# Start of the expert (MoE) stage on the tensor and scalar engines: first expert folded into the chunk loop, routing-weight copy placed ahead of it

A Trainium2 kernel in raw Bass, reviewed for correctness before it was run.

## The reference

~~~python
import numpy as np
import jax
import jax.numpy as jnp
def _softmax(x, axis=-1):
    return jax.nn.softmax(x, axis=axis)
def _gelu(x):
    return jax.nn.gelu(x, approximate=True)
def _silu(x):
    return jax.nn.silu(x)
def _sigmoid(x):
    return jax.nn.sigmoid(x)
def _layernorm(x, axis=-1, eps=1e-05):
    m = jnp.mean(x, axis=axis, keepdims=True)
    v = jnp.var(x, axis=axis, keepdims=True)
    return (x - m) / jnp.sqrt(v + eps)
def _scatter_add(tgt, idx, src, axis=0):
    return tgt.at[idx].add(src)
def _segment_sum(src, seg, n):
    return jax.ops.segment_sum(src, seg, n)
kernel_name = 'mk_metaformer_d1_conv_nhwc256_r4_6f48cd'
def setup_inputs(seed: int=0):
    np.random.seed(seed)
    _w = jnp.asarray
    def _rec_inputs():
        import jax
        import jax.numpy as jnp
        _gk = jax.random.key(seed)
        x = -0.0003929 + 0.9999 * jax.random.normal(jax.random.fold_in(_gk, 1), (2, 128, 16, 64), jnp.float32)
        return x
    x = _rec_inputs()
    def _L0_conv_setup():
        import jax, jax.numpy as jnp
        import numpy as np
        H = 64
        NL = 6
        N = 16
        DCONV = 4
        DIN = 128
        HEADS = 8
        P = 16
        CONVD = DIN + 2 * N
        PROJ = 2 * DIN + 2 * N + HEADS
        def rmsnorm(x, w, eps=1e-06):
            return x * jax.lax.rsqrt(jnp.mean(x * x, axis=-1, keepdims=True) + eps) * w
        def mamba2(x, Win, conv_w, conv_b, dt_bias, A_log, D, gnorm, Wout):
            b, l, _ = x.shape
            zxbcdt = x @ Win
            z = zxbcdt[..., :DIN]
            xBC = zxbcdt[..., DIN:DIN + CONVD]
            dt = zxbcdt[..., DIN + CONVD:]
            xp = jnp.pad(xBC, ((0, 0), (DCONV - 1, 0), (0, 0)))
            xc = conv_b + sum((xp[:, k:k + l, :] * conv_w[k] for k in range(DCONV)))
            xBC = jax.nn.silu(xc)
            xs = xBC[..., :DIN]
            B = xBC[..., DIN:DIN + N]
            C = xBC[..., DIN + N:]
            dt = jax.nn.softplus(dt + dt_bias)
            dA = jnp.exp(dt * -jnp.exp(A_log))
            xh = xs.reshape(b, l, HEADS, P)
            xdt = xh * dt[..., None]
            def step(h, inp):
                dA_t, xdt_t, B_t, C_t = inp
                h = dA_t[:, :, None, None] * h + xdt_t[..., None] * B_t[:, None, None, :]
                return (h, jnp.einsum('bhpn,bn->bhp', h, C_t))
            h0 = jnp.zeros((b, HEADS, P, N), x.dtype)
            _, ys = jax.lax.scan(step, h0, (jnp.swapaxes(dA, 0, 1), jnp.swapaxes(xdt, 0, 1), jnp.swapaxes(B, 0, 1), jnp.swapaxes(C, 0, 1)))
            y = jnp.swapaxes(ys, 0, 1) + D[None, None, :, None] * xh
            y = y.reshape(b, l, DIN) * jax.nn.silu(z)
            return rmsnorm(y, gnorm) @ Wout
        def dual_path(x, t_norm, t_Win, t_cw, t_cb, t_dtb, t_Alog, t_D, t_gn, t_Wout, b_norm, b_Win, b_cw, b_cb, b_dtb, b_Alog, b_D, b_gn, b_Wout):
            batch, time, bands, hdim = x.shape
            for i in range(NL):
                xt = x.reshape(batch * bands, time, hdim)
                xt = xt + mamba2(rmsnorm(xt, t_norm[i]), t_Win[i], t_cw[i], t_cb[i], t_dtb[i], t_Alog[i], t_D[i], t_gn[i], t_Wout[i])
                x = jnp.swapaxes(xt.reshape(batch, bands, time, hdim), 1, 2)
                xb = x.reshape(batch * time, bands, hdim)
                xb = xb + mamba2(rmsnorm(xb, b_norm[i]), b_Win[i], b_cw[i], b_cb[i], b_dtb[i], b_Alog[i], b_D[i], b_gn[i], b_Wout[i])
                x = xb.reshape(batch, time, bands, hdim)
            return x
        key = jax.random.key(seed)
        ks = jax.random.split(key, 3)
        x = jax.random.normal(ks[0], (2, 128, 16, H), jnp.float32)
        def make_params(k):
            kk = jax.random.split(k, 5)
            g = lambda kx, sh, s: jax.random.normal(kx, sh, jnp.float32) * s
            return dict(norm=jnp.ones((NL, H), jnp.float32), Win=g(kk[0], (NL, H, PROJ), H ** (-0.5)), cw=g(kk[1], (NL, DCONV, CONVD), 0.2), cb=jnp.zeros((NL, CONVD), jnp.float32), dtb=g(kk[2], (NL, HEADS), 0.5), Alog=jnp.log(jnp.abs(g(kk[3], (NL, HEADS), 1.0)) + 0.5), D=jnp.ones((NL, HEADS), jnp.float32), gn=jnp.ones((NL, DIN), jnp.float32), Wout=g(kk[4], (NL, DIN, H), DIN ** (-0.5)))
        tp = make_params(ks[1])
        bp = make_params(ks[2])
        out = {'x': x}
        for name, d in (('t', tp), ('b', bp)):
            for kname, v in d.items():
                out[f'{name}_{kname}'] = v
        return out
    _L0_conv_all = _L0_conv_setup()
    _L0_conv_in = {k: v for k, v in _L0_conv_all.items() if k in ('t_norm', 't_Win', 't_cw', 't_cb', 't_dtb', 't_Alog', 't_D', 't_gn', 't_Wout', 'b_norm', 'b_Win', 'b_cw', 'b_cb', 'b_dtb', 'b_Alog', 'b_D', 'b_gn', 'b_Wout')}
    del _L0_conv_all
    def _L0_ffn_setup():
        import jax, jax.numpy as jnp
        import numpy as np
        D_MODEL = 64
        N_EXPERTS = 16
        HIDDEN = 128
        SCALE = 0.02
        key = jax.random.key(seed)
        ks = jax.random.split(key, 5)
        x = jax.random.normal(ks[0], (4, 2048, D_MODEL), dtype=jnp.float32)
        gate_w = jax.random.normal(ks[1], (D_MODEL, N_EXPERTS), dtype=jnp.float32) * SCALE
        gate_b = jnp.zeros((N_EXPERTS,), dtype=jnp.float32)
        w1 = jax.random.normal(ks[2], (N_EXPERTS, D_MODEL, HIDDEN), dtype=jnp.float32) * SCALE
        w2 = jax.random.normal(ks[3], (N_EXPERTS, D_MODEL, HIDDEN), dtype=jnp.float32) * SCALE
        w3 = jax.random.normal(ks[4], (N_EXPERTS, HIDDEN, D_MODEL), dtype=jnp.float32) * SCALE
        return {'x': x, 'gate_w': gate_w, 'gate_b': gate_b, 'w1': w1, 'w2': w2, 'w3': w3}
    _L0_ffn_all = _L0_ffn_setup()
    _L0_ffn_in = {k: v for k, v in _L0_ffn_all.items() if k in ('gate_w', 'gate_b', 'w1', 'w2', 'w3')}
    del _L0_ffn_all
    return {'x': x, 'L0_conv_t_norm': _L0_conv_in['t_norm'], 'L0_conv_t_Win': _L0_conv_in['t_Win'], 'L0_conv_t_cw': _L0_conv_in['t_cw'], 'L0_conv_t_cb': _L0_conv_in['t_cb'], 'L0_conv_t_dtb': _L0_conv_in['t_dtb'], 'L0_conv_t_Alog': _L0_conv_in['t_Alog'], 'L0_conv_t_D': _L0_conv_in['t_D'], 'L0_conv_t_gn': _L0_conv_in['t_gn'], 'L0_conv_t_Wout': _L0_conv_in['t_Wout'], 'L0_conv_b_norm': _L0_conv_in['b_norm'], 'L0_conv_b_Win': _L0_conv_in['b_Win'], 'L0_conv_b_cw': _L0_conv_in['b_cw'], 'L0_conv_b_cb': _L0_conv_in['b_cb'], 'L0_conv_b_dtb': _L0_conv_in['b_dtb'], 'L0_conv_b_Alog': _L0_conv_in['b_Alog'], 'L0_conv_b_D': _L0_conv_in['b_D'], 'L0_conv_b_gn': _L0_conv_in['b_gn'], 'L0_conv_b_Wout': _L0_conv_in['b_Wout'], 'L0_ffn_gate_w': _L0_ffn_in['gate_w'], 'L0_ffn_gate_b': _L0_ffn_in['gate_b'], 'L0_ffn_w1': _L0_ffn_in['w1'], 'L0_ffn_w2': _L0_ffn_in['w2'], 'L0_ffn_w3': _L0_ffn_in['w3']}
def reference(x, L0_conv_t_norm, L0_conv_t_Win, L0_conv_t_cw, L0_conv_t_cb, L0_conv_t_dtb, L0_conv_t_Alog, L0_conv_t_D, L0_conv_t_gn, L0_conv_t_Wout, L0_conv_b_norm, L0_conv_b_Win, L0_conv_b_cw, L0_conv_b_cb, L0_conv_b_dtb, L0_conv_b_Alog, L0_conv_b_D, L0_conv_b_gn, L0_conv_b_Wout, L0_ffn_gate_w, L0_ffn_gate_b, L0_ffn_w1, L0_ffn_w2, L0_ffn_w3):
    import jax
    import jax.numpy as jnp
    def _L0_conv_ref(x, t_norm, t_Win, t_cw, t_cb, t_dtb, t_Alog, t_D, t_gn, t_Wout, b_norm, b_Win, b_cw, b_cb, b_dtb, b_Alog, b_D, b_gn, b_Wout):
        import jax, jax.numpy as jnp
        import numpy as np
        H = 64
        NL = 6
        N = 16
        DCONV = 4
        DIN = 128
        HEADS = 8
        P = 16
        CONVD = DIN + 2 * N
        PROJ = 2 * DIN + 2 * N + HEADS
        def rmsnorm(x, w, eps=1e-06):
            return x * jax.lax.rsqrt(jnp.mean(x * x, axis=-1, keepdims=True) + eps) * w
        def mamba2(x, Win, conv_w, conv_b, dt_bias, A_log, D, gnorm, Wout):
            b, l, _ = x.shape
            zxbcdt = x @ Win
            z = zxbcdt[..., :DIN]
            xBC = zxbcdt[..., DIN:DIN + CONVD]
            dt = zxbcdt[..., DIN + CONVD:]
            xp = jnp.pad(xBC, ((0, 0), (DCONV - 1, 0), (0, 0)))
            xc = conv_b + sum((xp[:, k:k + l, :] * conv_w[k] for k in range(DCONV)))
            xBC = jax.nn.silu(xc)
            xs = xBC[..., :DIN]
            B = xBC[..., DIN:DIN + N]
            C = xBC[..., DIN + N:]
            dt = jax.nn.softplus(dt + dt_bias)
            dA = jnp.exp(dt * -jnp.exp(A_log))
            xh = xs.reshape(b, l, HEADS, P)
            xdt = xh * dt[..., None]
            def step(h, inp):
                dA_t, xdt_t, B_t, C_t = inp
                h = dA_t[:, :, None, None] * h + xdt_t[..., None] * B_t[:, None, None, :]
                return (h, jnp.einsum('bhpn,bn->bhp', h, C_t))
            h0 = jnp.zeros((b, HEADS, P, N), x.dtype)
            _, ys = jax.lax.scan(step, h0, (jnp.swapaxes(dA, 0, 1), jnp.swapaxes(xdt, 0, 1), jnp.swapaxes(B, 0, 1), jnp.swapaxes(C, 0, 1)))
            y = jnp.swapaxes(ys, 0, 1) + D[None, None, :, None] * xh
            y = y.reshape(b, l, DIN) * jax.nn.silu(z)
            return rmsnorm(y, gnorm) @ Wout
        def dual_path(x, t_norm, t_Win, t_cw, t_cb, t_dtb, t_Alog, t_D, t_gn, t_Wout, b_norm, b_Win, b_cw, b_cb, b_dtb, b_Alog, b_D, b_gn, b_Wout):
            batch, time, bands, hdim = x.shape
            for i in range(NL):
                xt = x.reshape(batch * bands, time, hdim)
                xt = xt + mamba2(rmsnorm(xt, t_norm[i]), t_Win[i], t_cw[i], t_cb[i], t_dtb[i], t_Alog[i], t_D[i], t_gn[i], t_Wout[i])
                x = jnp.swapaxes(xt.reshape(batch, bands, time, hdim), 1, 2)
                xb = x.reshape(batch * time, bands, hdim)
                xb = xb + mamba2(rmsnorm(xb, b_norm[i]), b_Win[i], b_cw[i], b_cb[i], b_dtb[i], b_Alog[i], b_D[i], b_gn[i], b_Wout[i])
                x = xb.reshape(batch, time, bands, hdim)
            return x
        return dual_path(x, t_norm, t_Win, t_cw, t_cb, t_dtb, t_Alog, t_D, t_gn, t_Wout, b_norm, b_Win, b_cw, b_cb, b_dtb, b_Alog, b_D, b_gn, b_Wout)
    def _L0_ffn_ref(x, gate_w, gate_b, w1, w2, w3):
        import jax, jax.numpy as jnp
        import numpy as np
        D_MODEL = 64
        N_EXPERTS = 16
        HIDDEN = 128
        SCALE = 0.02
        n_experts = w1.shape[0]
        logits = jnp.einsum('bsd,de->bse', x, gate_w) + gate_b
        probs = jax.nn.softmax(logits, axis=-1)
        top_probs, top_idx = jax.lax.top_k(probs, 2)
        top_probs = top_probs / jnp.sum(top_probs, axis=-1, keepdims=True)
        dispatch = jnp.sum(jax.nn.one_hot(top_idx, n_experts, dtype=x.dtype) * top_probs[..., None], axis=-2)
        h1 = jnp.einsum('bsd,edh->bseh', x, w1)
        h2 = jnp.einsum('bsd,edh->bseh', x, w2)
        hidden = jax.nn.silu(h1) * h2
        expert_out = jnp.einsum('bseh,eho->bseo', hidden, w3)
        return jnp.einsum('bseo,bse->bso', expert_out, dispatch)
    def _gn(v, G=32, eps=1e-05):
        B_, H_, W_, C_ = v.shape
        g = v.reshape(B_, H_, W_, G, C_ // G)
        m = jnp.mean(g, axis=(1, 2, 4), keepdims=True)
        s = jnp.var(g, axis=(1, 2, 4), keepdims=True)
        return ((g - m) / jnp.sqrt(s + eps)).reshape(v.shape)
    def _ln_c(v, eps=1e-06):
        m = jnp.mean(v, axis=-1, keepdims=True)
        s = jnp.var(v, axis=-1, keepdims=True)
        return (v - m) / jnp.sqrt(s + eps)
    def _ln_t(v, eps=1e-05):
        m = jnp.mean(v, axis=-1, keepdims=True)
        s = jnp.var(v, axis=-1, keepdims=True)
        return (v - m) / jnp.sqrt(s + eps)
    def _to_tokens(v):
        B_, H_, W_, C_ = v.shape
        return v.reshape(B_, H_ * W_, C_)
    def _from_tokens(t, like):
        return t.reshape(like.shape)
    x = x + _L0_conv_ref(_ln_c(x), L0_conv_t_norm, L0_conv_t_Win, L0_conv_t_cw, L0_conv_t_cb, L0_conv_t_dtb, L0_conv_t_Alog, L0_conv_t_D, L0_conv_t_gn, L0_conv_t_Wout, L0_conv_b_norm, L0_conv_b_Win, L0_conv_b_cw, L0_conv_b_cb, L0_conv_b_dtb, L0_conv_b_Alog, L0_conv_b_D, L0_conv_b_gn, L0_conv_b_Wout)
    t = _to_tokens(x)
    t = t + _L0_ffn_ref(_ln_t(t), L0_ffn_gate_w, L0_ffn_gate_b, L0_ffn_w1, L0_ffn_w2, L0_ffn_w3)
    x = _from_tokens(t, x)
    return x
_drawn_inputs = setup_inputs
def setup_inputs(seed=0):
    import zlib
    import numpy as np
    out = dict(_drawn_inputs(seed))
    spreads = {'L0_conv_t_norm': (1.0, 0.2),
     'L0_conv_t_cb': (0.0, 0.1),
     'L0_conv_t_D': (1.0, 0.2),
     'L0_conv_t_gn': (1.0, 0.2),
     'L0_conv_b_norm': (1.0, 0.2),
     'L0_conv_b_cb': (0.0, 0.1),
     'L0_conv_b_D': (1.0, 0.2),
     'L0_conv_b_gn': (1.0, 0.2),
     'L0_ffn_gate_b': (0.0, 0.8)}
    factors = {'L0_ffn_gate_w': 8.0, 'L0_ffn_w1': 8.0, 'L0_ffn_w2': 8.0, 'L0_ffn_w3': 8.0}
    for name, (base, spread) in spreads.items():
        noise = np.random.default_rng([zlib.crc32(name.encode()), seed]).standard_normal(out[name].shape)
        drawn = base * np.exp(spread * noise) if base else spread * noise
        out[name] = jnp.asarray(drawn.astype(out[name].dtype))
    for name, factor in factors.items():
        out[name] = (out[name] * factor).astype(out[name].dtype)
    return out
~~~

## The kernel before

This version passed the check below.

Parts that the change does not touch are left out, as marked.

~~~python
from contextlib import ExitStack
import concourse.bass as bass
from concourse import mybir
ALU = mybir.AluOpType
ACT = mybir.ActivationFunctionType
AX = mybir.AxisListType
F32 = mybir.dt.float32
BF16 = mybir.dt.bfloat16
P = 128
QUAD = 32
NBATCH = 2
C = 64
TOK = 2048
NPAIR = TOK // P
NL = 6
DIN = 128
NST = 16
HEADS = 8
HD = DIN // HEADS
DCONV = 4
CONVD = DIN + 2 * NST
PROJ = 2 * DIN + 2 * NST + HEADS
SEQ = (128, 16)
QS = (P // SEQ[0], P // SEQ[1])
BANDS = 16
E = 16
HID = 128
BH = NBATCH * HEADS
NPART = 3
NBLK = 32
R_ONE = NPART * BH
R_TOP = P - NBLK
R_BLK = R_TOP
FAR = -30000.0
CK = 512
NCK = TOK // CK
W_C0 = 0
W_C1 = W_C0 + CONVD
W_Z = W_C1 + CONVD
W_DT = W_Z + DIN
W_OUT = W_DT + QUAD
W_D = W_OUT + C
W_DTB = W_D + DIN
W_NA = W_DTB + HEADS
W_ALL = W_NA + HEADS
G_COL = CK - P
GROUPS = ((0, 4), (4, 8), (8, 12), (12, 15), (15, 16))
NG = len(GROUPS)
def build(nc, a, out, n_layers=NL):
    with ExitStack() as ctx:
        def sb(name, shape, dt=F32):
            return ctx.enter_context(nc.sbuf_tensor(name, shape, dt))
        def sem(name):
            return ctx.enter_context(nc.semaphore(name))
        bank = [ctx.enter_context(nc.psum_tensor(f"bank{i}", [P, CK], F32)) for i in range(8)]
# ... lines 56 to 128 left out
        CBROWS = NL * CONVD // 16
        names = ("t", "b")
        N_WDMA = 28
        WD_CB = 4
        WD_ALL = 34
        N_FIRST = 7
        N_CONST = 51
        LN_STEPS = 8
        MIX_STEPS = 28
# ... lines 138 to 184 left out
        NSTEP = NBATCH * E
# ... lines 186 to 239 left out
        def _(sp):
# ... lines 241 to 243 left out
            for s, nm in enumerate(names):
                for d in range(2):
                    rows = slice(C * d, C * d + C)
                    sp.dma_start(win_raw[rows, s], a[f"{nm}_Win"].rearrange("l c n -> c l n")).then_inc(s_wld, 16)
                    sp.dma_start(small[rows, s, :, 0:1], a[f"{nm}_norm"].rearrange("l (c o) -> c l o", o=1),
                                 allow_slow_non_contiguous=True).then_inc(s_wld, 16)
                    sp.dma_start(cw_raw[rows, s], a[f"{nm}_cw"][:, d, :].partition_broadcast(C)).then_inc(s_wld, 16)
                    sp.dma_start(cw_raw2[rows, s], a[f"{nm}_cw"][:, 2 + d, :].partition_broadcast(C)).then_inc(s_wld, 16)
                sp.dma_start(small[:, s, :, 1:2], a[f"{nm}_gn"].rearrange("l (c o) -> c l o", o=1),
                                 allow_slow_non_contiguous=True).then_inc(s_wld, 16)
# ... lines 254 to 265 left out
            def weights_in(s, layer):
                sp.dma_start(wcur[s][:], wall[:, bass.ds(layer, 1), s, :].rearrange("p l n -> p (l n)")
                             ).then_inc(s_wcur, 16)
                sp.dma_start(bcur[s][:], ball[:, s, bass.ds(layer, 1), :].rearrange("p l n -> p (l n)")
                             ).then_inc(s_wcur, 16)
            sp.wait_ge(s_wd, WD_ALL)
            sp.wait_ge(s_bld, 16 * 2 * NPART)
            weights_in(0, 0)
            with sp.Fori(0, n_layers) as layer:
                for s in range(2):
# ... lines 276 to 284 left out
                    def target_in(m, u, first):
# ... lines 286 to 288 left out
                        if not first:
                            sp.wait_ge(s_seg, 4 * (NPAIR * g + j - 1))
                        for r in range(NPART):
                            sp.dma_start(target[u][R_ONE + r:R_ONE + r + 1, :, :],
                                         cum_t[BH * r:BH * (r + 1), bass.ds(j, 1), :].rearrange("h o t -> h (o t)")
                                         ).then_inc(s_tg[u], 16)
                    sp.wait_ge(s_h, NG * (g + 1))
# ... lines 296 to 311 left out
            for b in range(2):
                rows = slice(C * b, C * b + C)
                sp.dma_start(w1s[rows], a["w1"].rearrange("e c h -> c e h")).then_inc(s_ew, 16)
                sp.dma_start(w2s[rows], a["w2"].rearrange("e c h -> c e h")).then_inc(s_ew, 16)
                sp.dma_start(gate_w[rows, b, :], a["gate_w"]).then_inc(s_ew, 16)
            sp.wait_ge(s_h, NG * (2 * n_layers + 1))
            sp.dma_start(w3s, a["w3"].rearrange("e h c -> h e c")).then_inc(s_ew, 16)
            sp.dma_start(gate_b[:], a["gate_b"].partition_broadcast(P)).then_inc(s_ew, 16)
            with sp.Fori(0, NCK) as q:
                for b in range(NBATCH):
                    sp.wait_ge(s_acc, q + 1)
                    sp.dma_start(out[b].rearrange("t k c -> (t k) c").rearrange("(j p) c -> p j c", p=P)[
                        :, bass.ds(4 * q, 4), :], x_in[:, bass.ds(4 * q, 4), b, :]).then_inc(s_out, 16)
            sp.wait_ge(s_out, 16 * NBATCH * NCK)
        @block.gpsimd
        def _(pool):
# ... lines 328 to 351 left out
            const(pool.memset(ones3[:], 0.0))
            const(pool.memset(ones3[0:NPART, :], 1.0))
            const(pool.memset(target[0][:], 0.0))
            v = target[0][0:R_TOP]
            for r in range(NPART):
                const(pool.affine_select(out=v, in_=v, compare_op=ALU.not_equal, fill=-1.0, base=-BH * r,
                                         pattern=[[-1, BH], [0, P]], channel_multiplier=1))
            const(pool.memset(cum_t[:], 0.0))
            const(pool.memset(far_rows[:], 0.0))
            v = far_rows[R_BLK:P].rearrange("p (k t) -> p k t", k=NBLK)
# ... lines 362 to 373 left out
            const(pool.memset(parts[:], 0.0))
            const(pool.memset(parts[:, :, R_ONE:R_ONE + NPART], 1.0))
            for s in range(2):
                const(pool.memset(h_pad[s][:], 0.0))
# ... lines 378 to 381 left out
            with pool.Fori(0, n_layers) as layer:
                for s in range(2):
# ... lines 384 to 386 left out
                    def x_dt(m, u, first):
# ... lines 388 to 391 left out
                        for b in range(NBATCH):
                            for r in range(2):
                                ins = pool.tensor_tensor(
                                    out=xdt[u][:, b, :, r, HD * r:HD * (r + 1)],
                                    in0=xbc[u][:, b, 0:DIN].rearrange("p (k r d) -> p k r d", r=2, d=HD)[:, :, r, :],
                                    in1=dt_half[:, bass.ds(BH * j, BH)].rearrange(
                                        "p (b k r) -> p b k r", b=NBATCH, r=2)[:, b, :, r:r + 1]
                                        .to_broadcast([P, HEADS // 2, HD]),
# ... lines 400 to 412 left out
                    def add_x(m, u):
                        n, j = NPAIR * g + 2 * m + u, 2 * m + u
                        pool.wait_ge(s_on, n + 1)
                        o = x_io[1 - s][:].rearrange("p (t v) -> p t v", v=P)[:, bass.ds(j, 1), :]
                        if s == 1:
                            o = o.rearrange("p t (q v) -> p t v q", v=SEQ[1])
                        pool.tensor_tensor(out=o, in0=in_tiles(s, on[u][:]), in1=x_tokens(s, j, 1),
                                           op=ALU.add).then_inc(s_x, 1)
                    def step(m, u, j=None):
                        if j is None or j >= 2:
                            norm(m - 1, u, j is not None and j - 2 < 2)
                        if j is None or j + 1 < NPAIR:
                            x_dt(m + (u + 1) // 2, (u + 1) % 2, j is not None and j + 1 < 2)
                        if j is None or j >= 2:
                            add_x(m - 1, u)
                    for j in range(-1, 4):
# ... lines 429 to 440 left out
            for b in range(NBATCH):
                select(pool.memset(target[b][:], 0.0))
                for r in range(NPART):
                    v = target[b][QUAD * r:QUAD * (r + 1)]
                    select(pool.affine_select(out=v, in_=v, compare_op=ALU.not_equal, fill=1.0, base=-E * b,
                                              pattern=[[-1, E], [0, P]], channel_multiplier=1))
        @block.tensor
        def _(pe):
# ... lines 449 to 461 left out
            with pe.Fori(0, n_layers) as layer:
                for s in range(2):
# ... lines 464 to 467 left out
                    for c in range(NCK):
                        mm = pe.matmul(bank[4][QUAD * c:QUAD * (c + 1), :], w[:, W_DT:W_DT + QUAD],
                                       h_pad[s][:, 4 * c:4 * (c + 1), wide[s] - P:], start=True, stop=True)
                    mm.then_inc(s_dtp, 1)
# ... lines 472 to 499 left out
                    def turn_bc(m, u, first):
# ... lines 501 to 504 left out
                        for k in range(2):
                            for b in range(2):
                                row = QUAD * (2 * k + b)
                                t = pe.matmul(bank[4][row:row + NST, 0:P],
                                              xbc[u][:, b, DIN + NST * k:DIN + NST * (k + 1)], ident[:],
                                              start=True, stop=True)
                        t.then_inc(s_bt, 1)
                    def b_dot_c(m, u):
                        pe.wait_ge(s_btc, 2 * (NPAIR * g + 2 * m + u) + 2)
                        for b in range(2):
                            rows = slice(QUAD * b, QUAD * b + NST)
                            mm = pe.matmul(bank[(4, 0)[b]][:, G_COL:G_COL + P], bt[u][rows, :], ct[u][rows, :],
                                           start=True, stop=True)
                        mm.then_inc(s_g, 1)
                    def decays(m, u, q, first, first_pair=False):
# ... lines 520 to 525 left out
                        if first_pair:
                            if q == 0:
                                pe.wait_ge(s_ct0, g + 1)
                            tile = cum_t[:, 0, :]
                            pe.matmul(o[:], tile, head_neg[:, h0:h0 + 4, :].rearrange("p h t -> p (h t)"),
                                      start=True, stop=False, skip_group_check=True)
# ... lines 532 to 536 left out
                        if q == 0:
                            pe.wait_ge(s_tg[u], 16 * NPART * ((NPAIR // 2 - 1 + u) * g + m + u))
                        tile = cum_t[:, bass.ds(2 * m + u, 1), :].rearrange("p o t -> p (o t)")
                        pe.matmul(o[:], tile, target[u][:, h0:h0 + 4, :].rearrange("p h t -> p (h t)"),
                                  start=True, stop=True).then_inc(s_seg, 1)
                    def mix_states(m, u, first, second):
# ... lines 543 to 548 left out
                        for b in range(2):
# ... lines 550 to 552 left out
                            for r in range(2):
                                for k in range(HEADS // 2):
                                    mm = pe.matmul(bank[5][QUAD * k:QUAD * (k + 1), P * b:P * (b + 1)],
                                                   xdt[u][:, b, k, r, :], em[u][:, b, 2 * k + r, :],
                                                   start=False, stop=(r == 1), skip_group_check=True)
# ... lines 558 to 586 left out
                    def step(m, u, j=None):
                        nxt = (m + (u + 1) // 2, (u + 1) % 2)
                        prv = (m + (u - 1) // 2, (u - 1) % 2)
                        pr2 = (m - 1, u)
                        has_next = j is None or j + 1 < NPAIR
                        here = j is None or 0 <= j < NPAIR
                        pr3 = (m + (u - 3) // 2, (u - 1) % 2)
                        if here:
                            decays(m, u, 0, j == 0, j == 0)
                            decays(m, u, 1, j == 0, j == 0)
                        if j is None or 2 <= j <= NPAIR + 1:
                            project_out(*pr2, j is not None and j - 2 < 1)
                        if has_next:
                            project(*nxt, False)
                        if here:
                            decays(m, u, 2, False, j == 0)
                            decays(m, u, 3, False, j == 0)
                        if j is None or 1 <= j <= NPAIR:
                            mix_states(*prv, j is not None and j - 1 < 1, j is None or j >= 4)
                        if has_next:
                            turn_bc(*nxt, False)
                            project_z(*nxt, False)
                        if j is None or 2 <= j <= NPAIR + 1:
                            spread_r(*pr2)
                        if has_next:
                            b_dot_c(*nxt)
                        if j is None or j >= 3:
                            mean_x(*pr3, j is None or j <= NPAIR)
                    project(0, 0, True)
                    pe.wait_ge(s_dta, g + 1)
                    pe.matmul(bank[5][:, 0:NPAIR * BH], tri[s][:], dta_log[:],
                              start=True, stop=True).then_inc(s_cum, 1)
                    project_z(0, 0, True)
                    turn_bc(0, 0, True)
                    b_dot_c(0, 0)
                    pe.wait_ge(s_lo, g + 1)
                    for i in range(2):
                        ptb = bank[6 + i][:].bitcast(BF16)
                        for k in range(NPAIR // 2):
                            t = pe.transpose(ptb[0:R_TOP, P * k:P * (k + 1)], parts[:, NPAIR // 2 * i + k, :],
                                             identb[:])
                        t.then_inc(s_pt, 1)
                    for j in range(6):
                        step(j // 2, j % 2, j)
                    with pe.Fori(3, NPAIR // 2 - 1) as m:
                        step(m, 0)
                        step(m, 1)
                    for j in range(NPAIR - 2, NPAIR + 3):
                        step(j // 2, j % 2, j)
            pe.wait_ge(s_x, NPAIR * 2 * n_layers)
            to_features(s_bt2, lambda j: x_io[0][:, P * j:P * j + P], 0)
            pe.wait_ge(s_x1, NCK)
            pe.wait_ge(s_ln, 2 * LN_STEPS)
            to_features(s_tp, lambda j: sq[:, P * j:P * j + P], 1)
            pe.wait_ge(s_ew, 16 * 8)
            for j in range(NPAIR):
                if j % 4 == 0:
                    pe.wait_ge(s_x0, NCK + j // 4 + 1)
                mm = pe.matmul(bank[4][:, NBATCH * E * j:NBATCH * E * (j + 1)], x_io[1][:, P * j:P * j + P],
                               gate_w[:].rearrange("p b e -> p (b e)"), start=True, stop=True)
            mm.then_inc(s_gate, 1)
            def hidden_in(q, e, first=False):
                for w, k, used in ((w1s, 0, s_sil), (w2s, 1, s_u)):
                    for b in range(NBATCH):
                        if e >= 1 or not first:
                            pe.wait_ge(used, NSTEP * q + 2 * e + b - 1)
                        rows = slice(C * b, C * b + C)
                        pe.matmul(bank[2 * b + k][:], w[rows, e, :], xq[rows, :],
                                  start=True, stop=True).then_inc((s_h1, s_h2)[k], 1)
            def weight_in(q, e, first=False):
                for b in range(NBATCH):
                    if e >= 1 or not first:
                        pe.wait_ge(s_hid, NSTEP * q + 2 * e + b - 1)
                    pe.matmul(bank[4 + b][:], target[b][0:NPART * QUAD, e, :],
                              cum_t[0:NPART * QUAD, bass.ds(4 * q, 4), :].rearrange("k j t -> k (j t)"),
                              start=True, stop=True).then_inc(s_gb, 1)
            pe.wait_ge(s_xq, 1)
            hidden_in(0, 0, first=True)
            pe.wait_ge(s_mix, MIX_STEPS)
            for i in range(2):
                ptb = bank[6 + i][:].bitcast(BF16)
                for k in range(NPAIR // 2):
                    t = pe.transpose(ptb[0:NPART * QUAD, P * k:P * (k + 1)], parts[:, NPAIR // 2 * i + k, :], identb[:])
                t.then_inc(s_gt, 1)
            pe.wait_ge(s_gc, 2)
            pe.wait_ge(s_sel, NBATCH * (1 + NPART))
            def chunk(q, first=False):
                if not first:
                    pe.wait_ge(s_xq, q + 1)
                for e in range(E):
                    if e >= 1 or not first:
                        hidden_in(q, e, first)
                    weight_in(q, e, first)
                    if e >= 1:
                        expert_out(q, e - 1, first)
                    elif not first:
                        expert_out(q - 1, E - 1, False)
                    if e == 1 and not first:
                        sum_to_tokens(q - 1)
            def expert_out(q, e, first):
                pe.wait_ge(s_hid, NSTEP * q + 2 * e + 2)
                if e == 0 and not first:
                    pe.wait_ge(s_oc2, q)
                for b in range(NBATCH):
                    mm = pe.matmul(bank[6][C * b:C * (b + 1), :], w3s[:, e, :], hidden[e % 2][b],
                                   start=(e == 0), stop=(e == E - 1), skip_group_check=True)
                mm.then_inc(s_eo, 1)
            def sum_to_tokens(q):
                pe.wait_ge(s_oc2, q + 1)
                for t in range(4):
                    tr = pe.transpose(bank[7][:, P * t:P * (t + 1)], moe[:, P * t:P * (t + 1)], ident[:])
                tr.then_inc(s_ot, 1)
            chunk(0, first=True)
            with pe.Fori(1, NCK) as q:
                chunk(q)
            expert_out(NCK - 1, E - 1, False)
            sum_to_tokens(NCK - 1)
        @block.scalar
        def _(act):
            def norm_scalar(k, eps):
                act.wait_ge(s_ln, LN_STEPS * k + 3)
                act.activation(x_io[1][:], sq[:], ACT.Square).then_inc(s_ln, 1)
                act.wait_ge(s_ln, LN_STEPS * k + 5)
                act.activation(stat2[:], stat2[:], ACT.Ln, bias=eps[:], scale=1.0 / C).then_inc(s_ln, 1)
                act.wait_ge(s_ln, LN_STEPS * k + 6)
                act.activation(stat2[:], stat2[:], ACT.Exp, scale=-0.5).then_inc(s_ln, 1)
            act.preload_act_table_set("natural_log_exp_and_others")
            act.wait_ge(s_const, N_FIRST)
            norm_scalar(0, eps6)
            act.wait_ge(s_x0, NCK)
            for c in range(NCK):
                act.activation(sq[:, CK * c:CK * (c + 1)], x_io[0][:, CK * c:CK * (c + 1)],
                               ACT.Square).then_inc(s_sq, 1)
            for c in range(NCK):
                act.wait_ge(s_ms, c + 1)
                act.activation(rstd[:, CK * c:CK * (c + 1)], bank[c][:], ACT.Copy).then_inc(s_mc, 1)
            act.wait_ge(s_mc, NCK)
            for c in range(NG):
# ... lines 725 to 729 left out
            with act.Fori(0, n_layers) as layer:
                for s in range(2):
                    g = 2 * layer + s
                    act.wait_ge(s_dtp, g + 1)
                    act.activation(dtf[:], bank[4][:], ACT.Copy).then_inc(s_dtf, 1)
                    act.wait_ge(s_v, g + 1)
                    act.activation(dta[:], dtv[:], ACT.Abs).then_inc(s_abs, 1)
# ... lines 737 to 755 left out
                    def copy_bc(m, u):
                        act.wait_ge(s_bt, NPAIR * g + 2 * m + u + 1)
                        act.activation(bt[u][:], bank[4][0:2 * QUAD, 0:P], ACT.Copy).then_inc(s_btc, 1)
                        act.activation(ct[u][:], bank[4][2 * QUAD:P, 0:P], ACT.Copy).then_inc(s_btc, 1)
                    def exps(m, u, q, first):
                        n = NPAIR * g + 2 * m + u
# ... lines 762 to 772 left out
                    def add_eps(m, u, first):
                        n = NPAIR * g + 2 * m + u
                        act.wait_ge(s_o, n + 1)
                        if not first:
                            act.wait_ge(s_on, n - 1)
                        act.activation(oc[u][:], bank[6][:, 0:P], ACT.Copy).then_inc(s_oc, 1)
                        act.wait_ge(s_ss, n + 1)
                        if not first:
# ... lines 781 to 788 left out
                    def copy_mean(m, u):
                        n, j = NPAIR * g + 2 * m + u, 2 * m + u
                        act.wait_ge(s_mx, n + 1)
                        act.activation(ms_out(s, j), of_tile(bank[5][:, 2 * P:3 * P]), ACT.Copy).then_inc(s_mc, 1)
                    def log_mean(c):
                        act.wait_ge(s_mc, NCK + NPAIR * g + GROUPS[c][1])
# ... lines 795 to 797 left out
                    def copy_late_sums():
                        act.wait_ge(s_pt, 2 * g + 2)
                        act.activation(cum_t[0:R_TOP, NPAIR // 2:, :].rearrange("p j t -> p (j t)"),
                                       bank[7][:].bitcast(BF16)[0:R_TOP, :], ACT.Copy).then_inc(s_ct2, 1)
                    def step(m, u, j=None):
                        nxt = (m + (u + 1) // 2, (u + 1) % 2)
                        prv = (m + (u - 1) // 2, (u - 1) % 2)
                        pr2 = (m - 1, u)
                        has_next = j is None or j + 1 < NPAIR
                        here = j is None or 0 <= j < NPAIR
                        pr3 = (m + (u - 3) // 2, (u - 1) % 2)
                        if here:
                            exps(m, u, 0, j is not None and j < 2)
                            exps(m, u, 1, j is not None and j < 2)
                        if j == 0:
                            copy_late_sums()
                        if j is None or j >= 4:
                            copy_mean(m + (u - 4) // 2, u)
                        if j is None or 2 <= j <= NPAIR + 1:
                            add_eps(*pr2, j is not None and j - 2 < 2)
                        if has_next:
                            tanh(*nxt, False)
                        if j is None or 3 <= j <= NPAIR + 2:
                            square_x(*pr3, j is not None and j - 3 < 2)
                        if here:
                            exps(m, u, 2, j is not None and j < 2)
                            exps(m, u, 3, j is not None and j < 2)
                        if j == NPAIR - 1:
                            act.preload_act_table_set("natural_log_exp_and_others")
                        if j == NPAIR:
                            log_mean(0)
                            inverse_root(0)
                            log_mean(1)
                        if has_next:
                            copy_bc(*nxt)
                        if j is None or 1 <= j <= NPAIR:
                            squares(*prv, j is not None and j - 1 < 2)
                        if has_next:
                            tanh_z(*nxt, False)
                    tanh(0, 0, True)
                    act.wait_ge(s_cum, g + 1)
                    act.activation(part(0),
                                   bank[5][:, 0:NPAIR * BH].rearrange("p (j k) -> p j k", k=BH),
                                   ACT.Copy).then_inc(s_hi, 1)
                    copy_bc(0, 0)
                    tanh_z(0, 0, True)
                    for j in range(6):
                        step(j // 2, j % 2, j)
                    with act.Fori(3, NPAIR // 2 - 1) as m:
                        step(m, 0)
                        step(m, 1)
                    for j in range(NPAIR - 2, NPAIR + 4):
                        step(j // 2, j % 2, j)
                        if j == NPAIR + 1:
                            log_mean(2)
                            inverse_root(1)
                            inverse_root(2)
                        if j >= NPAIR + 2:
                            log_mean(j - NPAIR + 1)
                            inverse_root(j - NPAIR + 1)
            norm_scalar(1, eps5)
            act.wait_ge(s_mix, 3)
            act.activation(prob, prob, ACT.Exp).then_inc(s_prob, 1)
            act.preload_act_table_set("silu_and_others")
            act.wait_ge(s_x0, 2 * NCK)
            def copy_x(q):
                act.activation(xq, x_io[1][:, bass.ds(CK * q, CK)], ACT.Copy).then_inc(s_xq, 1)
            def copy_sum(q):
                act.wait_ge(s_eo, E * (q + 1))
                act.activation(moe, bank[6][:], ACT.Copy).then_inc(s_oc2, 1)
            def silu(q, e, b, first=False):
                k = NSTEP * q + 2 * e + b
                act.wait_ge(s_h1, k + 1)
                if e >= 1 or not first:
                    act.wait_ge(s_u, k - 1)
                act.activation(sil[b], bank[2 * b][:], ACT.Silu).then_inc(s_sil, 1)
            def chunk(q, first=False, last=False):
                for e in range(1 if first else 0, E):
                    for b in range(NBATCH):
                        silu(q, e, b, first)
                        if e == E - 1 and b == NBATCH - 1 and not last:
                            act.wait_ge(s_h2, NSTEP * (q + 1))
                            copy_x(q + 1)
                    if e == 0 and not first:
                        copy_sum(q - 1)
            copy_x(0)
            silu(0, 0, 0, first=True)
            silu(0, 0, 1, first=True)
            act.wait_ge(s_gt, 1)
            act.activation(cum_t[0:NPART * QUAD, 0:NPAIR // 2, :].rearrange("p j t -> p (j t)"),
                           bank[6][:].bitcast(BF16)[0:NPART * QUAD, :], ACT.Copy).then_inc(s_gc, 1)
            chunk(0, first=True)
            with act.Fori(1, NCK - 1) as q:
                chunk(q)
            chunk(NCK - 1, last=True)
            copy_sum(NCK - 1)
        @block.vector
        def _(dve):
            tm = sq[:].rearrange("p (t c) -> p t c", c=C)
            xi = x_in[:].rearrange("p j b c -> p (j b) c")
            sq2 = x_io[1][:].rearrange("p (t c) -> p t c", c=C)
            def spread(ap, n):
                return ap.rearrange("p (t o) -> p t o", o=1).to_broadcast([P, NPAIR * NBATCH, n])
            def norm_vector(k):
                dve.tensor_reduce(stat[:], xi, AX.X, ALU.add).then_inc(s_ln, 1)
                dve.wait_ge(s_ln, LN_STEPS * k + 1)
                dve.tensor_scalar(stat[:], stat[:], 1.0 / C, None, ALU.mult).then_inc(s_ln, 1)
                dve.wait_ge(s_ln, LN_STEPS * k + 2)
                dve.tensor_tensor(tm, xi, spread(stat[:], C), ALU.subtract).then_inc(s_ln, 1)
                dve.wait_ge(s_ln, LN_STEPS * k + 4)
                dve.tensor_reduce(stat2[:], sq2, AX.X, ALU.add).then_inc(s_ln, 1)
                dve.wait_ge(s_ln, LN_STEPS * k + 7)
                dve.tensor_tensor(tm, tm, spread(stat2[:], C), ALU.mult).then_inc(s_ln, 1)
            def from_banks(k, dst):
                for c in range(NCK):
                    dve.wait_ge(s_tp, NCK * k + c + 1)
                    dve.tensor_copy(dst[:, CK * c:CK * (c + 1)], bank[c][:]).then_inc(s_x0, 1)
            dve.wait_ge(s_ld, 16 * NBATCH)
            norm_vector(0)
            from_banks(0, x_io[0])
            dve.wait_ge(s_wld, 16 * N_WDMA)
            made = [0]
            def link(ins):
                made[0] += 1
                ins.then_inc(s_wd, 1)
                dve.wait_ge(s_wd, made[0])
            link(dve.tensor_copy(cb_part[:, 0, :], cb_raw[:]))
            link(dve.tensor_tensor(cb_rest[:], cb_raw[:], cb_part[:, 0, :], ALU.subtract))
            link(dve.tensor_copy(cb_part[:, 1, :], cb_rest[:]))
            link(dve.tensor_tensor(cb_part[:, 2, :], cb_rest[:], cb_part[:, 1, :], ALU.subtract))
            for s in range(2):
                wn = win_raw[:, s]
                link(dve.tensor_tensor(wn, wn, small[:, s, :, 0:1].to_broadcast([P, NL, PROJ]), ALU.mult))
                link(dve.tensor_tensor(wall[:, 0:NL, s, W_C0:W_C0 + CONVD], wn[:, :, DIN:DIN + CONVD], cw_raw[:, s],
                                       ALU.mult))
                link(dve.tensor_tensor(wall[:, 0:NL, s, W_C1:W_C1 + CONVD], wn[:, :, DIN:DIN + CONVD], cw_raw2[:, s],
# ... lines 934 to 951 left out
            dve.wait_ge(s_const, N_CONST)
            for k, (dst, src) in enumerate(((target[0], far_rows), (cum_t, one_rows))):
                dve.tensor_copy(dst[R_BLK:P], src[R_BLK:P].rearrange("p (o t) -> p o t", o=1).to_broadcast(
                    [NBLK, BH, P])).then_inc(s_tm, 1)
            dve.wait_ge(s_tm, 2)
            dve.tensor_copy(target[1][:], target[0][:]).then_inc(s_tm, 1)
            for c in range(NG):
                x_by_r(dve, 0, c, 0)
            dve.wait_ge(s_tm, 3)
            dve.tensor_copy(head_neg, target[0][:]).then_inc(s_tm, 1)
            dve.tensor_scalar(head_row[0:R_TOP], target[0][0:R_TOP], -1.0, None, ALU.mult).then_inc(s_tm, 1)
            with dve.Fori(0, n_layers) as layer:
                for s in range(2):
# ... lines 965 to 974 left out
                    dve.wait_ge(s_wcur, 32 * (g + 1))
                    cols = bank[4][:].rearrange("p (t k) -> p t k", k=QUAD)[:, :, 0:BH].rearrange(
                        "p t (b h) -> p t b h", h=HEADS)
                    dve.tensor_tensor(heads(dtv), cols, per_head(W_DTB), ALU.add).then_inc(s_v, 1)
# ... lines 979 to 996 left out
                    def gate_z(m, u):
                        n, j = NPAIR * g + 2 * m + u, 2 * m + u
                        dve.wait_ge(s_thz, n + 1)
                        dve.scalar_tensor_tensor(
                            out=z_all[:, bass.ds(j, 1), :, :].rearrange("p o b t -> p (o b t)"),
                            in0=thz[:].rearrange("p b t -> p (b t)"), scalar=1.0, in1=bank[1][:, 0:NBATCH * P],
                            op0=ALU.add, op1=ALU.mult).then_inc(s_z, 1)
# ... lines 1004 to 1018 left out
                    def gate_y(m, u, first):
# ... lines 1020 to 1024 left out
                        dve.tensor_tensor(yg[u][:], bank[5][:, 0:2 * P].rearrange("p (b t) -> p b t", b=2),
                                          z_all[:, bass.ds(j, 1), :, :].rearrange("p o b t -> p (o b) t"),
                                          ALU.mult).then_inc(s_yg, 1)
                    def norm_out(m, u, first):
# ... lines 1029 to 1034 left out
                    def step(m, u, j=None):
                        nxt = (m + (u + 1) // 2, (u + 1) % 2)
                        prv = (m + (u - 1) // 2, (u - 1) % 2)
                        has_next = j is None or j + 1 < NPAIR
                        here = j is None or 0 <= j < NPAIR
                        if here:
                            weigh(m, u, 0)
# ... lines 1042 to 1044 left out
                        if here:
                            weigh(m, u, 2)
                            weigh(m, u, 3)
                        if j is None or 1 <= j <= NPAIR:
                            gate_y(*prv, j is not None and j - 1 < 2)
                        if j is None or j >= 2:
                            norm_out(m - 1, u, j is not None and j - 2 < 2)
                        if has_next:
# ... lines 1053 to 1065 left out
                    early = bank[6][:].bitcast(BF16)[0:R_TOP, :]
                    dve.tensor_copy(cum_t[0:R_TOP, 0, :], early[:, 0:P]).then_inc(s_ct0, 1)
                    dve.tensor_copy(cum_t[0:R_TOP, 1:NPAIR // 2, :].rearrange("p j t -> p (j t)"),
                                    early[:, P:]).then_inc(s_ct, 1)
                    gate_z(0, 0)
# ... lines 1071 to 1122 left out
            def mix_part(i):
                return parts[:, :, QUAD * i:QUAD * (i + 1)]
            mixed(dve.tensor_copy(mix_part(0), mixv))
            mixed(dve.tensor_tensor(left, mixv, mix_part(0), ALU.subtract))
            mixed(dve.tensor_copy(mix_part(1), left))
            mixed(dve.tensor_tensor(mix_part(2), left, mix_part(1), ALU.subtract))
            assert made2[0] == MIX_STEPS
            dve.wait_ge(s_gt, 2)
            dve.tensor_copy(cum_t[0:NPART * QUAD, NPAIR // 2:, :].rearrange("p j t -> p (j t)"),
                            bank[7][:].bitcast(BF16)[0:NPART * QUAD, :]).then_inc(s_gc, 1)
            def add_sum(q):
                dve.wait_ge(s_ot, q + 1)
                v = x_in[:, bass.ds(4 * q, 4), :, :].rearrange("p j b c -> p (j b c)")
                dve.tensor_tensor(v, bank[7][:], v, ALU.add).then_inc(s_acc, 1)
            def chunk(q, first=False):
                for e in range(E):
                    for b in range(NBATCH):
                        k = NSTEP * q + 2 * e + b
                        dve.wait_ge(s_sil, k + 1)
                        dve.wait_ge(s_h2, k + 1)
                        dve.tensor_tensor(act_h[b], sil[b], bank[2 * b + 1][:], ALU.mult).then_inc(s_u, 1)
                        dve.wait_ge(s_gb, k + 1)
                        dve.wait_ge(s_u, k + 1)
                        if e >= 2 or not first:
                            dve.wait_ge(s_eo, E * q + e - 1)
                        dve.tensor_tensor(hidden[e % 2][b], act_h[b], bank[4 + b][:], ALU.mult).then_inc(s_hid, 1)
                    if e == 2 and not first:
                        add_sum(q - 1)
# ... lines 1151 to 1154 left out
_INS = ["x"] + [f"L0_conv_{k}_{n}" for k in ("t", "b")
                for n in ("norm", "Win", "cw", "cb", "dtb", "Alog", "D", "gn", "Wout")] + [
    f"L0_ffn_{n}" for n in ("gate_w", "gate_b", "w1", "w2", "w3")]
def kernel(**inputs):
# ... lines 1159 to 1164 left out
    for name in _INS:
        v = _np.ascontiguousarray(inputs[name])
        arrays[f"in_{name}"] = v
        args[name.replace("L0_conv_", "").replace("L0_ffn_", "")] = nc.dram_tensor(
            f"in_{name}", v.shape, _mybir.dt.from_np(v.dtype), kind="ExternalInput").ap()
    out = nc.dram_tensor("out", inputs["x"].shape, _mybir.dt.from_np(_np.dtype("float32")),
# ... lines 1171 to 1174 left out
~~~

## The change

The version gives every 512-token chunk of the expert stage the same shape. The tensor engine issues both hidden projections and the routing-weight broadcast of an expert from one helper, `experts_in`, and the scalar engine runs all sixteen experts of a chunk in one loop. For chunk 0, the transposed routing weights are first copied into `cum_t` by the scalar and vector engines. Expert 0 then starts inside the ordinary loop, with no special prologue.

~~~diff
--- before.py
+++ after.py
@@ -644,25 +644,8 @@
                     pe.wait_ge(s_x0, NCK + j // 4 + 1)
                 mm = pe.matmul(bank[4][:, NBATCH * E * j:NBATCH * E * (j + 1)], x_io[1][:, P * j:P * j + P],
                                gate_w[:].rearrange("p b e -> p (b e)"), start=True, stop=True)
             mm.then_inc(s_gate, 1)
-            def hidden_in(q, e, first=False):
-                for w, k, used in ((w1s, 0, s_sil), (w2s, 1, s_u)):
-                    for b in range(NBATCH):
-                        if e >= 1 or not first:
-                            pe.wait_ge(used, NSTEP * q + 2 * e + b - 1)
-                        rows = slice(C * b, C * b + C)
-                        pe.matmul(bank[2 * b + k][:], w[rows, e, :], xq[rows, :],
-                                  start=True, stop=True).then_inc((s_h1, s_h2)[k], 1)
-            def weight_in(q, e, first=False):
-                for b in range(NBATCH):
-                    if e >= 1 or not first:
-                        pe.wait_ge(s_hid, NSTEP * q + 2 * e + b - 1)
-                    pe.matmul(bank[4 + b][:], target[b][0:NPART * QUAD, e, :],
-                              cum_t[0:NPART * QUAD, bass.ds(4 * q, 4), :].rearrange("k j t -> k (j t)"),
-                              start=True, stop=True).then_inc(s_gb, 1)
-            pe.wait_ge(s_xq, 1)
-            hidden_in(0, 0, first=True)
             pe.wait_ge(s_mix, MIX_STEPS)
             for i in range(2):
                 ptb = bank[6 + i][:].bitcast(BF16)
                 for k in range(NPAIR // 2):
@@ -670,14 +653,26 @@
                 t.then_inc(s_gt, 1)
             pe.wait_ge(s_gc, 2)
             pe.wait_ge(s_sel, NBATCH * (1 + NPART))
             def chunk(q, first=False):
-                if not first:
-                    pe.wait_ge(s_xq, q + 1)
+                def experts_in(e):
+                    again = e >= 1 or not first
+                    for w, k, used in ((w1s, 0, s_sil), (w2s, 1, s_u)):
+                        for b in range(NBATCH):
+                            if again:
+                                pe.wait_ge(used, NSTEP * q + 2 * e + b - 1)
+                            rows = slice(C * b, C * b + C)
+                            pe.matmul(bank[2 * b + k][:], w[rows, e, :], xq[rows, :],
+                                      start=True, stop=True).then_inc((s_h1, s_h2)[k], 1)
+                    for b in range(NBATCH):
+                        if again:
+                            pe.wait_ge(s_hid, NSTEP * q + 2 * e + b - 1)
+                        pe.matmul(bank[4 + b][:], target[b][0:NPART * QUAD, e, :],
+                                  cum_t[0:NPART * QUAD, bass.ds(4 * q, 4), :].rearrange("k j t -> k (j t)"),
+                                  start=True, stop=True).then_inc(s_gb, 1)
+                pe.wait_ge(s_xq, q + 1)
                 for e in range(E):
-                    if e >= 1 or not first:
-                        hidden_in(q, e, first)
-                    weight_in(q, e, first)
+                    experts_in(e)
                     if e >= 1:
                         expert_out(q, e - 1, first)
                     elif not first:
                         expert_out(q - 1, E - 1, False)
@@ -861,32 +856,29 @@
             act.preload_act_table_set("silu_and_others")
             act.wait_ge(s_x0, 2 * NCK)
             def copy_x(q):
                 act.activation(xq, x_io[1][:, bass.ds(CK * q, CK)], ACT.Copy).then_inc(s_xq, 1)
+            copy_x(0)
+            act.wait_ge(s_gt, 1)
+            act.activation(cum_t[0:NPART * QUAD, 0:NPAIR // 2, :].rearrange("p j t -> p (j t)"),
+                           bank[6][:].bitcast(BF16)[0:NPART * QUAD, :], ACT.Copy).then_inc(s_gc, 1)
+            act.wait_ge(s_gc, 2)
             def copy_sum(q):
                 act.wait_ge(s_eo, E * (q + 1))
                 act.activation(moe, bank[6][:], ACT.Copy).then_inc(s_oc2, 1)
-            def silu(q, e, b, first=False):
-                k = NSTEP * q + 2 * e + b
-                act.wait_ge(s_h1, k + 1)
-                if e >= 1 or not first:
-                    act.wait_ge(s_u, k - 1)
-                act.activation(sil[b], bank[2 * b][:], ACT.Silu).then_inc(s_sil, 1)
             def chunk(q, first=False, last=False):
-                for e in range(1 if first else 0, E):
+                for e in range(E):
                     for b in range(NBATCH):
-                        silu(q, e, b, first)
+                        k = NSTEP * q + 2 * e + b
+                        act.wait_ge(s_h1, k + 1)
+                        if e >= 1 or not first:
+                            act.wait_ge(s_u, k - 1)
+                        act.activation(sil[b], bank[2 * b][:], ACT.Silu).then_inc(s_sil, 1)
                         if e == E - 1 and b == NBATCH - 1 and not last:
-                            act.wait_ge(s_h2, NSTEP * (q + 1))
+                            act.wait_ge(s_h2, k + 1)
                             copy_x(q + 1)
                     if e == 0 and not first:
                         copy_sum(q - 1)
-            copy_x(0)
-            silu(0, 0, 0, first=True)
-            silu(0, 0, 1, first=True)
-            act.wait_ge(s_gt, 1)
-            act.activation(cum_t[0:NPART * QUAD, 0:NPAIR // 2, :].rearrange("p j t -> p (j t)"),
-                           bank[6][:].bitcast(BF16)[0:NPART * QUAD, :], ACT.Copy).then_inc(s_gc, 1)
             chunk(0, first=True)
             with act.Fori(1, NCK - 1) as q:
                 chunk(q)
             chunk(NCK - 1, last=True)
~~~

## The check

The check is the build for the chip, then a run in the instruction-level simulator with its race detector on. The run must end, and the outputs must be finite and agree with the reference within bounds. The ways it can end:

A. it passes
B. a data race: two accesses to the same memory (SBUF, PSUM or DRAM) that nothing orders, a PSUM bank conflict among them
C. a semaphore race: a wait that different increments can meet, or an increment or clear that is not ordered with a wait and can change what the wait sees
D. deadlock or hang: instructions wait on each other for ever, whether the build finds the cycle, the simulator stops, or the run times out
E. NaN or inf turns up in an output or on the way
F. wrong values: finite, but they differ from the reference by more than the check allows
G. a read of memory that was never written or still holds another tile's data, or an access out of bounds
H. the build refuses the kernel: no space, an operand or instruction that the hardware rules do not allow, or a check of the builder such as low-precision accumulation
I. the chip stops the program with an error

## The review, before the run

The arithmetic is unchanged. What moves is the first expert's four hidden matmuls on PE and its two Silu calls on ACT. Both now come after the routing transposes and after the copies into `cum_t`. The main risk is a wait cycle at the new start, followed by count slips in the rewritten loops.

**Start order, deadlock.** PE waits for `s_mix` at 28, transposes into banks 6 and 7 (`s_gt` 1, 2), then waits for `s_gc` 2, `s_sel` 8 and `s_xq` 1. ACT runs `copy_x(0)`, waits for `s_gt` 1, copies bank 6 to `cum_t` (one `s_gc`), then waits for `s_gc` 2. DVE finishes its mixing, waits for `s_gt` 2 and copies bank 7 (the other `s_gc`).
- The new `act.wait_ge(s_gc, 2)` depends only on DVE's copy, which depends on PE's transposes. Those wait on no ACT instruction that comes after `copy_x(0)`.
- ACT's `s_prob` increment precedes all of this. The chain has no cycle unless a DVE or Pool line not shown waits on `s_h1`, `s_h2` or `s_sil` before the transposes. The visible DVE waits on `s_sil` and `s_h2` are all inside its `chunk`.

**Semaphore `s_gc`.** There are two increments in all, from two engines, and both waits ask for 2. No wait can be met by the wrong one.

**PE counts.** `experts_in(e)` waits for `NSTEP * q + 2 * e + b - 1`, the same numbers as before.
- For q=0, e=0, `again` is false, and banks 0–5 have no earlier expert user.
- For e=1, b=0 it asks for 1, which is the step that last used that bank. For q=1, e=0, b=0 it asks for 31, which is step 30, also b=0. Both are right.
- The order of hidden matmuls, weight matmuls, then `expert_out(q, e - 1)` is kept for every later trip.
- `pe.wait_ge(s_xq, q + 1)` is now unconditional and gives 1 at q=0, which `copy_x(0)` meets.

**ACT counts.** With k = 32q + 2e + b, the last step has k + 1 = 32(q + 1). So `act.wait_ge(s_h2, k + 1)` equals the old `NSTEP * (q + 1)`. It protects `xq` from being overwritten before every w2 matmul of the chunk has read it. The w1 matmuls precede those on PE.
- Chunk 0 issues 32 Silu calls, where it had 2 + 30. The middle trips and the last are unchanged.
- `copy_sum` is still skipped at q=0, so `s_oc2` totals 4.

**Banks 0–3.** DVE last reads them in `from_banks(1)`. The gate loop's wait on `s_x0` reaches NCK + 4 = 8 before any expert matmul. Starting later only adds order.

**Bank 4.** It holds the gate logits, and `s_mix` 28 comes before the first weight matmul. This is unchanged.

**Banks 6 and 7.** ACT and DVE read the transposes before `s_gc` reaches 2, and PE waits for that before `expert_out` or `sum_to_tokens` writes there. The PSUM page of the Trainium skill makes two engines in one bank and quadrant an error, and this wait excludes it.

**`cum_t`.** Both halves are written before PE reads them, through the same `s_gc` wait.

**`xq`, `sil`, `act_h`, `hidden`, `moe`.** These look like views of older buffers whose declarations are not shown. `copy_x(0)` keeps its place after the `s_x0` wait. The first writes to `sil` now follow `s_mix` and `s_gc`, through PE's `s_h1`. Any overlap with mixing scratch is therefore ordered more strictly than in the passing version.

**Expert pipeline.** `experts_in(e)` needs `s_hid` up to 2e. For that, DVE needs `expert_out(e - 3)`, which was issued in PE's trip e − 2. There is no cycle.

**Activation table.** `silu_and_others` is loaded before the copies, and Copy was already used under that set.

**Shapes, dtypes, numerics.** Operands, slices and accumulation flags are identical.

The place that deserves the least trust is the start order, because the end of Pool's work and DVE's mixing are partly unseen. No visible line makes either depend on the moved instructions. The cost is lost overlap, which the check does not measure.

A 95%, B 1.5%, C 0.5%, D 1.5%, E 0.3%, F 0.5%, G 0.3%, H 0.3%, I 0.1%

Forecast: A

## The result

The version passed the check.

## Which parts matter

Each of these was run through the same check:

- the change without its part at lines 648 to 664 (from `def hidden_in(q, e, first=False):`) of the kernel before: failed with a data race ("PsumBankConflict: PSUM bank conflict (core 0): Activation READ(bank0) and the earlier PE WRITE(bank0) both use PSUM bank 0, partitions 0-31, and nothing orders them: the earlier instruction is PE instruction #8645 and engine Activation is only synchronized with PE instructions through #8644. Two engines may not access one 2048-byte PSUM bank within the same 32-partition quadrant at the same time, reads included and whether or not their bytes overlap (here partitions 0-127 on PE and 0-127 on Activation): the bank is one single-ported RAM per partition and")
- the change without its part at lines 868 to 879 (from `def silu(q, e, b, first=False):`) of the kernel before: deadlocked ("DeadlockException: Deadlock detected! / simulate(): machine quiescent with 40 timeline(s) still parked — deadlock: /   core 0 I-3269: parked on DeviceAcquire { device: Engine { engine: PE, component: WAIT_STAGE }, role: OTHER, parts: DeviceParts { mask: 65535, mode: 0 } }")

## Why

The change takes expert 0 of chunk 0 out of a prologue and puts it into the ordinary loop on two engines. It holds because each engine still issues that expert's work exactly once, and the counts start from the same point on both sides.

**Expert 0 on PE.** Before, `hidden_in(0, 0, first=True)` ran early, and `chunk` skipped it with `if e >= 1 or not first:`. Now `chunk` calls `experts_in(e)` for every e, and the early call is gone. Chunk 0 still gives 32 increments of `s_h1` and 32 of `s_h2`.

ACT's first Silu waits for `s_h1` at 1. In the new code the only matmul that can supply that value is the one in `experts_in(0)` that writes `bank[0]`.

The run without the part at lines 648 to 664 decides this. The early call stayed, so expert 0 was issued twice. The early matmul already met ACT's wait. The second write to the same bank has no wait for the Silu that reads it, because `again` is false at q=0, e=0. The detector reported an Activation read and a PE write of bank 0 with nothing ordering them. That the second matmul is the write reported is read from the code; the message gives only instruction numbers.

**Expert 0 on ACT.** Before, two `silu` calls came ahead of the loop, and the loop began at `range(1 if first else 0, E)`. Now the loop is `range(E)` and the two calls are gone. Chunk 0 gives 32 increments of `s_sil` either way.

The run without the part at lines 868 to 879 decides this. The early calls were gone, but the loop still began at e=1, so no Silu was issued for expert 0. On PE, `experts_in(0)` comes first and brings `s_h1` to 2; next is `experts_in(1)`, whose first wait is `s_sil` at 1. On ACT, the first Silu is k=2, which waits for `s_h1` at 3. Only PE's later matmul can supply that, so each waits for the other. DVE's first step also waits for `s_sil` at 1. The tool shows a timeline parked on acquiring PE's WAIT_STAGE, which agrees; the shown text does not say which wait held it.

**Start order.** In ACT's code `copy_x(0)` comes first, then the wait for `s_gt` 1, the copy into `cum_t`, and the wait for `s_gc` 2. In PE's code the transposes that raise `s_gt` come before its own `s_gc` wait and before `s_xq`. Nothing PE needs before the transposes lies after ACT's new wait. The passing run confirms there is no cycle.

ACT's `act.wait_ge(s_gc, 2)` looks redundant by the code. ACT's next work waits on `s_h1`, and PE raises that only after its own `pe.wait_ge(s_gc, 2)`. Dropping the ACT wait was not run.

**Banks 6 and 7, and `cum_t`.** PE's `pe.wait_ge(s_gc, 2)` stands between both copies and the first weight matmul, and before any write by `expert_out` or `sum_to_tokens`. A wait for 1 could be met by DVE's copy alone, and the first weight matmul, which waits on nothing else from ACT's copy, could then read ACT's half of `cum_t` unfinished. The writes to banks 6 and 7 also wait on `s_hid`, which follows ACT's own `s_gc` wait through `s_sil`. Not run.

**Reuse of `xq`.** `act.wait_ge(s_h2, k + 1)` sits at e=15, b=1, where k + 1 is 32(q + 1), the old `NSTEP * (q + 1)`. A wait for k would leave the last w2 matmul free to read `xq` during the copy. Not run.

**Not settled.** Some declarations and part of DVE's mixing are not printed, so that every buffer sharing memory with `xq` and `sil` is properly ordered rests on the passing run alone.

## On a chip

Correctness on the chip was not run, and nothing shown points to a difference. Speed is also open: expert 0's four hidden matmuls no longer run ahead of the `s_mix` wait, so PE may idle there, and the TensorE page of the Trainium skill says that a few microseconds of idling halves the array clock again.

## The review in hindsight

The review was right. The steps that decided it were the counts: "Chunk 0 issues 32 Silu calls, where it had 2 + 30", and the remark that for q=0, e=0 `again` is false with no earlier expert user in banks 0–5. The two runs with a part left out break exactly these. One issues expert 0 twice on PE, so the unguarded first trip does have an earlier user. The other never issues it on ACT.

The start-order argument also stands; it followed ACT's new wait to DVE's copy and on to PE's transposes. The review named that order as the place deserving least trust. The runs show that the agreement between removed prologue and widened loop carries weight too; no run tried the start order by itself. The review counted that agreement for ACT; on PE it said that the matmuls move and that banks 0–5 have no earlier expert user, but it did not total `s_h1`. It also did not note that ACT's new `s_gc` wait adds no needed order. Neither point alters the conclusion.

## What to carry to other kernels

When a prologue step is folded into a loop, check on every engine that the prologue call is gone and that the loop now starts at that step. A call left in place doubles that step's increments, so a consumer's wait can be met by the earlier copy while the second write to the bank goes unordered. A start index left at 1 removes that step's increments and can leave both engines waiting on each other. Total each semaphore over the first trip on both sides before following any other wait.
